# A change to a kernel

A Trainium2 kernel in Tile for eight cores. Each change is traced through the code before it is run; then its result is given, and at the end why.

## The inputs

From the reference program:

~~~python
kernel_name = 'mk_cond_resid_d4_seqx_r4_5d671f'
~~~

The reference program's inputs, by name, type and shape, before any split over the cores:

~~~text
x: bfloat16 [128, 64, 1024]
cond_128: bfloat16 [128, 128]
fside_S_0: bfloat16 [64]
L0_cond_weight: bfloat16 [64, 16, 9]
L0_cond_c_weight: bfloat16 [64, 128]
L1_cond_W0: bfloat16 [128, 128]
L1_cond_b0: bfloat16 [128]
L1_cond_W1: bfloat16 [128, 128]
L1_cond_b1: bfloat16 [128]
L1_cond_W2: bfloat16 [128, 8]
L1_cond_b2: bfloat16 [8]
L1_cond_weight: bfloat16 [8, 64, 64, 1]
L1_cond_bias_k: bfloat16 [8, 64]
L2_cond_W0: bfloat16 [128, 128]
L2_cond_b0: bfloat16 [128]
L2_cond_W1: bfloat16 [128, 128]
L2_cond_b1: bfloat16 [128]
L2_cond_W2: bfloat16 [128, 8]
L2_cond_b2: bfloat16 [8]
L2_cond_weight: bfloat16 [8, 64, 64, 1]
L2_cond_bias_k: bfloat16 [8, 64]
L3_cond_W0: bfloat16 [128, 128]
L3_cond_b0: bfloat16 [128]
L3_cond_W1: bfloat16 [128, 128]
L3_cond_b1: bfloat16 [128]
L3_cond_W2: bfloat16 [128, 8]
L3_cond_b2: bfloat16 [8]
L3_cond_weight: bfloat16 [8, 64, 64, 1]
L3_cond_bias_k: bfloat16 [8, 64]
~~~

## The kernel

This version passes the check below.

~~~python
import ml_dtypes
import numpy as np
import concourse.bass as bass
from concourse import libnrt, mybir
from concourse.libnrt import PhysicalAddress
BF = mybir.dt.bfloat16
F32 = mybir.dt.float32
ACTF = mybir.ActivationFunctionType
ALU = mybir.AluOpType
AX = mybir.AxisListType
ENG = mybir.EngineType
L = 1024
NP = 8
NS = 16
R8 = ("core_a", "core_b", "hbm")
def input_shard_spec():
    return {"x": (R8, None, None), "cond_128": (R8, None)}
C_ID, C_ME, C_MH, C_SEL, C_END = 0, 128, 136, 152, 256
def _consts():
    p = np.arange(128)
    t = np.zeros((128, C_END))
    t[:, C_ID : C_ID + 128] = np.eye(128)
    t[:, C_ME : C_ME + 8] = p[:, None] // 16 == np.arange(8)[None, :]
    t[:, C_MH : C_MH + 16] = p[:, None] % 16 == np.arange(16)[None, :]
    t[:, C_SEL : C_SEL + 48] = p[:, None] == np.arange(48)[None, :] // 16
    return t.astype(ml_dtypes.bfloat16)
def _bc(ap, dims):
    return bass.AP(ap.tensor, ap.offset, [list(ap.ap[0])] + [list(d) for d in dims])
def kernel(tc, ins, outs):
    nc = tc.nc
    table = nc.inline_tensor(_consts(), name="ktable")
    with (
        tc.tile_pool(name="sb", bufs=1) as sb,
        tc.tile_pool(name="ps", bufs=1, space=bass.MemoryType.PSUM) as ps,
        tc.manual_schedule(engines={ENG.PE, ENG.Activation, ENG.DVE, ENG.SP, ENG.Pool}),
    ):
        _body(tc, nc, ins, outs[0], table, sb, ps)
def _body(tc, nc, ins, out, table, sb, ps):
    x = ins["x"]
    W = lambda l, n: ins["L%d_cond_%s" % (l + 1, n)]
    cores = list(range(8))
    S, A, G, V = nc.sync, nc.scalar, nc.gpsimd, nc.vector
    mm = nc.tensor.matmul
    cst = sb.tile([128, C_END], BF, name="cst")
    cond = sb.tile([16, 128], BF, name="cond")
    w0 = sb.tile([128, 3, 128], BF, name="w0")
    w1 = sb.tile([128, 3, 128], BF, name="w1")
    w2 = sb.tile([128, 3, 8], BF, name="w2")
    brow = sb.tile([128, 264], BF, name="brow")
    fcol = sb.tile([128, 1], BF, name="fcol")
    cw = sb.tile([64, 16, 9], BF, name="cw")
    ccw = sb.tile([64, 128], BF, name="ccw")
    wn = sb.tile([64, 8, 64], BF, name="wn")
    w23 = sb.tile([128, 2, 256], BF, name="w23")
    bkx = sb.tile([128, 3, 64], BF, name="bkx")
    xs = [sb.tile([128, L + 8], BF, name="xs%d" % p) for p in range(NP)]
    xd = lambda p: x[2 * p : 2 * p + 2].rearrange("s c l -> (s c) l")
    h1p = sb.tile([128, 3, 48], BF, name="h1p")
    ee = sb.tile([128, 8, 16], BF, name="ee")
    dg = sb.tile([128, 48], BF, name="dg")
    dummy = sb.tile([1, 1], F32, name="dummy")
    zero = sb.tile([128, 128], BF, name="zero")
    V.memset(zero[:], 0.0)
    V.memset(dummy[:], 0.0)
    V.memset(brow[:], 0.0)
    V.memset(bkx[:], 0.0)
    V.memset(h1p[:], 0.0)
    V.memset(ee[:], 0.0)
    V.memset(dg[:], 0.0)
    for p in range(NP):
        V.memset(xs[p][:, 0:4], 0.0)
        V.memset(xs[p][:, L + 4 : L + 8], 0.0)
    A.activation(dummy[:], dummy[:], ACTF.Gelu)
    def lb(eng, l, which):
        c0, c1 = {"b0": (0, 128), "b1": (128, 256), "b2": (256, 264)}[which]
        eng.dma_start(out=brow[l : l + 1, c0:c1], in_=W(l, which)[:].unsqueeze(0))
    def lw(eng, l, which):
        t = {"W0": w0, "W1": w1, "W2": w2}[which]
        eng.dma_start(out=t[:, l, :], in_=W(l, which)[:, :])
    def lbk(eng, l):
        t = bkx[:, l]
        dst = bass.AP(t.tensor, t.offset, [[t.ap[0][0] * 16, 8], [1, 64]])
        eng.dma_start(out=dst, in_=W(l, "bias_k")[:, :])
    def lx(eng, p):
        eng.dma_start(out=xs[p][:, 4 : L + 4], in_=xd(p))
    S.dma_start(out=cond[:], in_=ins["cond_128"][:, :])
    S.dma_start(out=cst[:], in_=table[:, :])
    G.dma_start(out=cw[:], in_=ins["L0_cond_weight"][:, :, :])
    for l in range(3):
        lw(S, l, "W0")
        lb(G, l, "b0")
    lw(S, 0, "W1")
    lw(S, 1, "W1")
    lx(S, 0)
    lw(S, 2, "W1")
    lb(S, 2, "b1")
    lb(G, 0, "b1")
    lb(G, 1, "b1")
    lb(G, 0, "b2")
    lw(S, 0, "W2")
    lw(S, 1, "W2")
    lw(G, 2, "W2")
    lb(S, 2, "b2")
    lb(G, 1, "b2")
    S.dma_start(out=wn[:], in_=W(0, "weight")[:, :, :, 0].rearrange("k o i -> o k i"))
    for l in (1, 2):
        S.dma_start(out=w23[:, l - 1], in_=W(l, "weight")[:, :, :, 0].rearrange("k (h l) i -> (k h) (l i)", h=16))
    G.dma_start(out=ccw[:], in_=ins["L0_cond_c_weight"][:, :])
    lx(G, 1)
    fs = ins["fside_S_0"][:]
    S.dma_start(out=fcol[:], in_=bass.AP(fs.tensor, fs.offset, [[0, 2], [1, 64], [1, 1]]))
    for l in range(3):
        lbk(G, l)
    for p in range(2, NP - 2):
        lx(S, p)
    ident = cst[:, C_ID : C_ID + 128]
    sel = cst[:, C_SEL : C_SEL + 48]
    def bank(tag):
        return ps.tile([128, 512], F32, tag=tag, name=tag, bufs={"f": 4, "cv": 3, "m": 1}[tag])
    pd = bank("cv")
    def warm(n, cols=512):
        for _ in range(n):
            mm(pd[:, 0:cols], lhsT=zero[:], rhs=_bc(zero[:], [[0, cols // 128], [1, 128]]), start=True, stop=True)
    cT = sb.tile([128, NS], BF, name="cT")
    h0 = sb.tile([128, 48], BF, name="h0")
    warm(5)
    pc = bank("f")
    mm(pc[:, 0:16], lhsT=cond[:], rhs=cst[0:16, C_ID : C_ID + 16], start=True, stop=True)
    V.tensor_copy(cT[:], pc[:, 0:16])
    warm(1)
    ex = sb.tile([64, 9, 2, 64], BF, name="ex")
    wc = sb.tile([128, 9, 64], BF, name="wc")
    cwv = cw[:]
    for k0, k1 in ((0, 5), (5, 9)):
        V.tensor_tensor(
            ex[:, k0:k1, 0].rearrange("p k (g c) -> p k g c", g=4),
            bass.AP(cwv.tensor, cwv.offset + k0, [list(cwv.ap[0]), [1, k1 - k0], [0, 4], [9, 16]]),
            _bc(cst[0:64, C_ME : C_ME + 4], [[0, k1 - k0], [1, 4], [0, 16]]),
            op=ALU.mult,
        )
    V.tensor_tensor(ex[:, 4, 0], ex[:, 4, 0], cst[0:64, C_ID : C_ID + 64], op=ALU.add)
    V.tensor_copy(ex[:, :, 1], ex[:, :, 0])
    def mlp(w, src, b, fill):
        ph = bank("f")
        for l in range(3):
            mm(ph[:, 16 * l : 16 * l + 16], lhsT=w[:, l, :], rhs=src(l), start=l == 0, stop=False, skip_group_check=True)
            fill(l)
        mm(ph[:, 0:48], lhsT=b, rhs=sel, start=False, stop=True, skip_group_check=True)
        return ph
    ph = mlp(w0, lambda l: cT[:], brow[:, 0:128], lambda l: warm(1, (512, 384, 128)[l]))
    A.activation(h0[:], ph[:, 0:48], ACTF.Gelu)
    for k0, k1 in ((0, 5), (5, 9)):
        pt = bank("cv")
        for k in range(k0, k1):
            mm(
                pt[:, 64 * (k - k0) : 64 * (k - k0) + 64],
                lhsT=ex[:, k].rearrange("p d c -> p (d c)"),
                rhs=cst[0:64, C_ID : C_ID + 64],
                start=True,
                stop=True,
            )
        n = k1 - k0
        V.tensor_copy(wc[:, k0:k1], pt[:, 0 : 64 * n].rearrange("p (k o) -> p k o", k=n))
    ys = [sb.tile([128, 512], BF, name="ys%d" % n) for n in range(NS)]
    res = [sb.tile([128, L], BF, name="res%d" % p) for p in range(NP)]
    cf = sb.tile([128, NS], F32, name="cf")
    cvb = {}
    cp = lambda eng: A.copy if eng is A else V.tensor_copy
    def conv(p, k0, k1):
        if k0 == 0:
            cvb[p] = [bank("cv"), bank("cv")]
        for k in range(k0, k1):
            for s, j in ((0, 0), (1, 1), (0, 1), (1, 0)):
                h = slice(64 * s, 64 * s + 64)
                mm(
                    cvb[p][s][64 * j : 64 * j + 64, :],
                    lhsT=wc[h, k, :],
                    rhs=xs[p][h, 512 * j + k : 512 * j + k + 512],
                    start=k == 0,
                    stop=k == 8,
                )
    def cevac(p, s, eng):
        cp(eng)(ys[2 * p + s][:], cvb[p][s][:])
    def bevac0(s):
        A.activation(ys[s][:], cvb[0][s][:], ACTF.Identity, bias=cf[:, s : s + 1])
    ph1 = mlp(w1, lambda l: h0[:, 16 * l : 16 * l + 16], brow[:, 128:256], lambda l: None)
    A.activation(_bc(h1p[:], [[64, 3], [1, 16]]), ph1[:, 0:48].rearrange("p (l n) -> p l n", l=3), ACTF.Gelu)
    conv(0, 0, 4)
    pl = bank("f")
    for l in (0, 1, 2):
        mm(pl[0:48, 0:8], lhsT=h1p[:, l, :], rhs=w2[:, l, :], start=l == 0, stop=False)
    mm(pl[0:48, 0:8], lhsT=sel, rhs=brow[:, 256:264], start=False, stop=True)
    conv(0, 4, 8)
    nmax = sb.tile([48, 1], F32, name="nmax")
    ssum = sb.tile([48, 1], F32, name="ssum")
    rsum = sb.tile([48, 1], F32, name="rsum")
    V.tensor_reduce(nmax[:], pl[0:48, 0:8], axis=AX.X, op=ALU.max, negate=True)
    A.activation(ee[0:48], _bc(pl[0:48, 0:8], [[1, 8], [0, 16]]), ACTF.Exp, bias=nmax[:], accum_out=ssum[:])
    pm = bank("m")
    ccT = sb.tile([128, 64], BF, name="ccT")
    mm(pm[:, 0:64], lhsT=ccw[:], rhs=cst[0:64, C_ID : C_ID + 64], start=True, stop=True)
    wt = sb.tile([128, 4, 64], BF, name="wt")
    wnv = wn[:]
    pt = bank("f")
    for lo in range(4):
        mm(
            pt[:, 64 * lo : 64 * lo + 64],
            lhsT=bass.AP(wnv.tensor, wnv.offset + lo, [list(wnv.ap[0]), [4, 128]]),
            rhs=cst[0:64, C_ID : C_ID + 64],
            start=True,
            stop=True,
        )
    A.copy(wt[:].rearrange("p a o -> p (a o)"), pt[:, 0:256])
    V.reciprocal(rsum[:], ssum[:])
    V.tensor_scalar(dg[0:48, :], cst[0:48, C_ID : C_ID + 48], rsum[:], 16.0, op0=ALU.mult, op1=ALU.mult)
    V.tensor_copy(ccT[:], pm[:, 0:64])
    pa = bank("f")
    mm(pa[:, 0:48], lhsT=ee[:].rearrange("p k h -> p (k h)"), rhs=dg[:], start=True, stop=True)
    conv(0, 8, 9)
    for h in (0, 64):
        mm(pm[h : h + 64, 64:80], lhsT=ccT[:], rhs=cT[:], start=True, stop=True)
    pas = sb.tile([128, 48], BF, name="pas")
    b1 = sb.tile([64, NS, 64], BF, name="b1")
    b2t = sb.tile([64, NS, 64], BF, name="b2t")
    b3t = sb.tile([64, NS, 64], BF, name="b3t")
    pr = sb.tile([64, NS, 64], BF, name="pr")
    mb = sb.tile([128, NS, 64], BF, name="mb")
    bm = sb.tile([64, 2, NS], BF, name="bm")
    ob = sb.tile([128, NP], F32, name="ob")
    cb = sb.tile([64, NS], BF, name="cb")
    class Chain:
        def __init__(self, n0, c, split=False):
            self.split = split
            self.n0, self.c, self.w = n0, c, 64 * c
            self.att = sb.tile([128, 3, 16, c], BF, name="att%d" % n0)
        def attg(self, src, l0=0, l1=3):
            n0, c, nl = self.n0, self.c, l1 - l0
            V.tensor_tensor(
                self.att[:, l0:l1],
                _bc(cst[:, C_MH : C_MH + 16], [[0, nl], [1, 16], [0, c]]),
                _bc(src[:, 16 * l0 + n0 : 16 * l0 + n0 + 1], [[16, nl], [0, 16], [1, c]]),
                op=ALU.mult,
            )
        def place(self, l):
            return getattr(self, "MAB"[l])
        def agg(self, *ls, seed=True):
            for l in ls:
                t = bank("f")
                setattr(self, "MAB"[l], t)
                if seed:
                    mm(
                        t[0:64, 0 : self.w],
                        lhsT=ident[:, 0:64],
                        rhs=_bc(cst[:, C_ID : C_ID + 1], [[1, 4], [4, 16], [0, self.c]]),
                        start=True,
                        stop=False,
                        skip_group_check=True,
                    )
            g = 16 * self.c
            for l in ls:
                for lo in range(4):
                    mm(
                        self.place(l)[0:64, g * lo : g * lo + g],
                        lhsT=w23[:, l - 1, 64 * lo : 64 * lo + 64] if l else wt[:, lo, :],
                        rhs=self.att[:, l].rearrange("p h n -> p (h n)"),
                        start=not seed,
                        stop=not seed or lo == 3,
                        skip_group_check=True,
                    )
        def aevac(self, l, eng, add=False):
            dst = {0: b1, 1: b2t, 2: b3t}[l][:, self.n0 : self.n0 + self.c, :].rearrange("p n (h l) -> p n h l", h=16)
            src = _bc(self.place(l)[0:64, 0:1], [[1, self.c], [self.c, 16], [16 * self.c, 4]])
            if not add:
                cp(eng)(dst, src)
            else:
                V.tensor_tensor(dst, src, _bc(cst[0:64, C_ID : C_ID + 1], [[0, self.c], [4, 16], [1, 4]]), op=ALU.add)
        def spot(self, i):
            if self.split:
                return (self.A, self.M)[i], self.w
            return None, self.w + 64 * i
        def qmm(self):
            for i in range(self.c):
                n = self.n0 + i
                t, o = self.spot(i)
                d = (t or self.A)[0:64, o : o + 64]
                if self.split:
                    mm(d, lhsT=b2t[:, n, :], rhs=cst[0:64, C_ID : C_ID + 64], start=True, stop=False, skip_group_check=True)
                mm(d, lhsT=b2t[:, n, :], rhs=b1[:, n, :], start=not self.split, stop=True, skip_group_check=True)
        def mmm(self):
            for i in range(self.c):
                n = self.n0 + i
                t, o = self.spot(i)
                o += 64 * self.split
                for d in range(2):
                    mm((t or self.M)[64 * d : 64 * d + 64, o : o + 64], lhsT=pr[:, n, :], rhs=b3t[:, n, :], start=True, stop=True, skip_group_check=True)
        def _pevac(self, dst, bank, h, o, eng):
            if self.split:
                for i in range(2):
                    cp(eng)(dst[:, self.n0 + i, :], self.spot(i)[0][0:h, self.w + o : self.w + o + 64])
            else:
                cp(eng)(
                    dst[:, self.n0 : self.n0 + self.c, :],
                    bank[0:h, self.w : 2 * self.w].rearrange("p (n o) -> p n o", n=self.c),
                )
        def qevac(self, eng):
            self._pevac(pr, self.A, 64, 0, eng)
        def mevac(self, eng):
            self._pevac(mb, self.M, 128, 64, eng)
        def bias2(self):
            a, b = self.n0, self.n0 + self.c
            mm(pm[0:64, 112 + a : 112 + b], lhsT=bkx[:, 1, :], rhs=pas[:, 16 + a : 16 + b], start=True, stop=False, skip_group_check=True)
            for n in range(a, b):
                mm(pm[0:64, 112 + n : 113 + n], lhsT=b2t[:, n, :], rhs=bm[:, 0, n : n + 1], start=False, stop=True, skip_group_check=True)
            c = self.c // 2
            o = 128 + self.n0
            for s in range(2):
                v = pas[:, 32 + self.n0 + s : 32 + self.n0 + s + 1]
                mm(pm[64 * s : 64 * s + 64, o : o + c], lhsT=bkx[:, 2, :], rhs=_bc(v, [[2, c]]), start=True, stop=False, skip_group_check=True)
        def b2evac(self, eng):
            cp(eng)(bm[:, 1, self.n0 : self.n0 + self.c], pm[0:64, 112 + self.n0 : 112 + self.n0 + self.c])
        def bias3(self):
            self._cols(b3t, bm[:, 1], self.split)
        def bias1(self):
            self._cols(mb, cb, True)
        def _cols(self, st, v, stop):
            o = 128 + self.n0
            for i in range(self.c):
                n, s = self.n0 + i, i % 2
                d = pm[64 * s : 64 * s + 64, o + i // 2 : o + i // 2 + 1]
                mm(d, lhsT=st[0:64, n, :], rhs=v[:, n : n + 1], start=False, stop=stop, skip_group_check=True)
        def bevac(self, eng):
            c = self.c // 2
            cp(eng)(ob[:, self.n0 // 2 : self.n0 // 2 + c], pm[:, 128 + self.n0 : 128 + self.n0 + c])
    fb = {}
    def final(p):
        fb[p] = [bank("f"), bank("f")]
        for j in range(2):
            for s in range(2):
                h = slice(64 * j, 64 * j + 64)
                n = 2 * p + s
                mm(fb[p][j][64 * s : 64 * s + 64, :], lhsT=mb[h, n, :], rhs=ys[n][h, :], start=True, stop=True)
    def fevac(p, j, eng, a=0, b=512):
        dst, src = res[p][:, 512 * j + a : 512 * j + b], fb[p][j][:, a:b]
        if eng is A:
            A.activation(dst, src, ACTF.Identity, bias=ob[:, p : p + 1])
        else:
            V.tensor_scalar(dst, src, ob[:, p : p + 1], None, op0=ALU.add)
    def fevac4(p):
        for a in (0, 256):
            fevac(p, 0, V, a, a + 256)
            fevac(p, 1, A, a, a + 256)
    c0, c1, c2 = Chain(0, 2, split=True), Chain(2, 2), Chain(4, 4)
    c0.attg(pa, 0, 2)
    c0.attg(pa, 2, 3)
    V.tensor_copy(pas[:], pa[:, 0:48])
    V.tensor_tensor(cf[:], pm[:, 64:80], _bc(fcol[:], [[0, 16]]), op=ALU.add)
    c0.agg(1, 0, seed=False)
    c0.aevac(1, V, add=True)
    c0.aevac(0, A)
    mm(pm[0:64, 96:112], lhsT=bkx[:, 0, :], rhs=pas[:, 0:16], start=True, stop=True)
    c0.agg(2, seed=False)
    V.tensor_copy(bm[:, 0], pm[0:64, 96:112])
    c0.aevac(2, V, add=True)
    bevac0(0)
    c0.qmm()
    c0.bias2()
    c0.qevac(V)
    bevac0(1)
    c0.b2evac(V)
    c0.mmm()
    c0.mevac(V)
    V.tensor_copy(cb[:], cf[0:64])
    conv(1, 0, 1)
    c0.bias3()
    c0.bevac(V)
    c1.attg(pas)
    fb[0] = [[bank("f"), bank("f")], [bank("f"), bank("f")]]
    for b in range(2):
        for j in range(2):
            for s in range(2):
                h = slice(64 * j, 64 * j + 64)
                mm(
                    fb[0][j][b][64 * s : 64 * s + 64, 0:256],
                    lhsT=mb[h, s, :],
                    rhs=ys[s][h, :].rearrange("p (i b c) -> p i b c", b=2, c=128)[:, :, b],
                    start=True,
                    stop=True,
                    skip_group_check=True,
                )
    for i in range(4):
        for b, eng in ((0, V), (1, A)):
            dst, src = res[0][:, 256 * i + 128 * b : 256 * i + 128 * b + 128], fb[0][i // 2][b][:, 128 * (i % 2) : 128 * (i % 2) + 128]
            if eng is A:
                A.activation(dst, src, ACTF.Identity, bias=ob[:, 0:1])
            else:
                last = V.tensor_scalar(dst, src, ob[:, 0:1], None, op0=ALU.add)
    for arm in tc.SwitchCoreId([ENG.SP], n=128):
        for p in (NP - 2, NP - 1):
            d = S.dma_start(out=xs[p][:, 4 : L + 4], in_=xd(p))
            if arm.logical % 8:
                tc.add_manual_dep(d.ins, last.ins.name, mybir.DependencyInfo(mybir.DependencyClass.Sync, mybir.DependencyReason.DATA), reason="load behind the first sends")
    conv(1, 1, 4)
    c1.agg(1, 0)
    c1.aevac(1, V)
    c1.aevac(0, A)
    conv(1, 4, 5)
    c1.qmm()
    c1.agg(2)
    c1.qevac(V)
    c2.attg(pas)
    c1.aevac(2, A)
    conv(1, 5, 8)
    c1.mmm()
    c1.mevac(V)
    conv(1, 8, 9)
    cevac(1, 0, A)
    cevac(1, 1, V)
    c1.bias2()
    c1.b2evac(A)
    c2.agg(1, 0)
    c2.aevac(1, V)
    c2.aevac(0, A)
    c1.bias3()
    c1.bias1()
    c1.bevac(V)
    final(1)
    fevac4(1)
    conv(2, 0, 3)
    c2.qmm()
    c2.bias2()
    c2.agg(2)
    c2.qevac(V)
    c2.b2evac(V)
    c2.aevac(2, A)
    conv(2, 3, 6)
    c2.mmm()
    c2.mevac(V)
    c2.bias3()
    conv(2, 6, 9)
    c2.bias1()
    cevac(2, 0, A)
    cevac(2, 1, V)
    c2.bevac(V)
    chains = {4: (8, 4), 6: (12, 4)}
    for p in range(3, NP):
        c = Chain(*chains[p]) if p in chains else None
        if c:
            c.attg(pas)
        if p == 3:
            final(2)
            fevac4(2)
            conv(p, 0, 3)
        else:
            conv(p, 0, 3)
            final(p - 1)
            fevac(p - 1, 0, V)
            fevac(p - 1, 1, A)
        if c:
            c.agg(1, 0)
            c.aevac(1, V)
            c.aevac(0, A)
        conv(p, 3, 5)
        if c:
            c.qmm()
            c.bias2()
            c.agg(2)
            c.qevac(V)
            c.b2evac(V)
            c.aevac(2, A)
        conv(p, 5, 7)
        if c:
            c.mmm()
            c.mevac(V)
            c.bias3()
        conv(p, 7, 9)
        if c:
            c.bias1()
            c.bevac(V)
        cevac(p, 0, A)
        cevac(p, 1, V)
    final(NP - 1)
    fevac(NP - 1, 0, V)
    fevac(NP - 1, 1, A)
    land = [sb.tile([128, 7, L], BF, name="land%d" % p) for p in range(NP)]
    ov = out.rearrange("(r p s) c l -> p (s c) r l", r=8, p=NP)
    near, far, rest = (1, 4), (4, 8), (1, 8)
    qs = [(a, a + 256) for a in (0, 512, 256, 768)]
    hs = [(0, 512), (512, L)]
    pieces = [(0, [(a, a + 256)], side) for a in (0, 256, 512, 768) for side in (near, far)]
    pieces += [(1, [qs[0]], rest), (1, [qs[1]], rest), (1, qs[2:], rest)]
    pieces += [(2, qs[:2], rest), (2, qs[2:], rest)]
    pieces += [(3, [h], rest) for h in hs] + [(p, [(0, L)], rest) for p in (4, 5, 6, 7)]
    owns = {0: [0], 8: [1], 10: [2], 13: [3], 15: [4, 5], 17: [6], 18: [7]}
    with tc.collective(replica_groups=[cores], shared_outs=[t[:] for t in land], sems=len(pieces)) as cc:
        for arm in tc.SwitchCoreId([ENG.Pool, ENG.SP], n=128):
            rank = arm.logical % 8
            base = arm.logical - rank
            phys = [libnrt.logical_to_physical_core_id(base + r, arm.node_id_4, trn_type="TRN2") for r in range(8)]
            masks = [libnrt.get_dma_mask_from_physical(phys[r], phys[0]) for r in range(8)]
            root = PhysicalAddress.from_phys(phys[0], node_id=arm.node_id_4)
            if rank:
                for i, (p, cols, (r0, r1)) in enumerate(pieces):
                    for a, b in cols if r0 <= rank < r1 else []:
                        cc.remote_dma(
                            land[p][:, rank - 1, a:b],
                            res[p][:, a:b],
                            remote_sem=cc.sems[i],
                            pid=root.pnc,
                            routing_id=root.rid,
                            dma_engine_mask=masks[rank],
                        )
            else:
                cc.wait_entry_barrier(synchronizes=[t[:] for t in land])
                def own(p):
                    for a, b in hs if p >= 5 else [(0, L)]:
                        nc.sync.dma_start(out=ov[p, :, 0, a:b], in_=res[p][:, a:b])
                def remote(i):
                    p, cols, (r0, r1) = pieces[i]
                    n = sum(bin(masks[r]).count("1") for r in range(r0, r1)) * len(cols)
                    v = [land[p][:, r0 - 1 : r1 - 1, a:b] for a, b in cols]
                    cc.wait_inc(cc.sems[i], n, acquire=v)
                    for (a, b), t in zip(cols, v):
                        nc.sync.dma_start(out=ov[p, :, r0:r1, a:b], in_=t)
                for i in range(len(pieces)):
                    for p in owns.get(i, []):
                        own(p)
                    remote(i)
~~~

## The check

Each version is built for the chip and then run in the instruction-level simulator with its race detector on. The run must end, and the outputs must be finite and agree with the reference within bounds. A version can fail by a data race, a semaphore race, a deadlock, NaN or inf, wrong values, a read of memory that it has not written, or a refusal by the build. The simulator fills memory that was never written with NaN and refuses most reads of bytes that still belong to an earlier tile. Tile gives a tile its slot at its first write; tiles of one tag take their slots in the order in which the code first writes them, while other ready work may be reordered; a deadlock over slots is found when the kernel is built.

## Change 1, to the kernel above

~~~diff
--- before.py
+++ after.py
@@ -374,22 +374,29 @@
     c0.bias3()
     c0.bevac(V)
     c1.attg(pas)
-    fb[0] = [[bank("f"), bank("f")], [bank("f"), bank("f")]]
+    fb0 = [bank("f") for _ in range(4)]
+    def final0(b, c, blocks):
+        for s in range(2):
+            j = blocks[0] // 4
+            h = slice(64 * j, 64 * j + 64)
+            o, n = 128 * (blocks[0] % 4), len(blocks)
+            mm(
+                fb0[b][64 * s : 64 * s + 64, c : c + 128 * n],
+                lhsT=mb[h, s, :],
+                rhs=_bc(ys[s][h, o : o + 1], [[256, n], [1, 128]]),
+                start=True,
+                stop=True,
+                skip_group_check=True,
+            )
+    final0(0, 0, [0])
+    final0(1, 0, [1])
     for b in range(2):
-        for j in range(2):
-            for s in range(2):
-                h = slice(64 * j, 64 * j + 64)
-                mm(
-                    fb[0][j][b][64 * s : 64 * s + 64, 0:256],
-                    lhsT=mb[h, s, :],
-                    rhs=ys[s][h, :].rearrange("p (i b c) -> p i b c", b=2, c=128)[:, :, b],
-                    start=True,
-                    stop=True,
-                    skip_group_check=True,
-                )
+        final0(2 + b, 0, [2 + b])
+        final0(2 + b, 128, [4 + b, 6 + b])
     for i in range(4):
         for b, eng in ((0, V), (1, A)):
-            dst, src = res[0][:, 256 * i + 128 * b : 256 * i + 128 * b + 128], fb[0][i // 2][b][:, 128 * (i % 2) : 128 * (i % 2) + 128]
+            dst = res[0][:, 256 * i + 128 * b : 256 * i + 128 * b + 128]
+            src = fb0[2 * (i > 0) + b][:, 128 * max(i - 1, 0) : 128 * max(i - 1, 0) + 128]
             if eng is A:
                 A.activation(dst, src, ACTF.Identity, bias=ob[:, 0:1])
             else:
~~~

### Trace

1. The diff has one hunk, in four parts.
 - Allocation: `fb[0] = [[...],[...]]` becomes `fb0 = [bank("f") for _ in range(4)]`. Tag "f", four tiles of [128, 512] F32, one bank each, with `bufs` 4.
 - The new `final0(b, c, blocks)` issues two matmuls (s = 0, 1) into `fb0[b]` at partitions 64*s, columns from c.
 - The calls place block 0 in bank 0, block 1 in bank 1, and blocks 2+b, 4+b and 6+b in bank 2+b.
 - The evacuation of `res[0]` takes its source from `fb0[2 * (i > 0) + b]` at column 128*max(i-1, 0). The `dst` expression is the same, only on its own line.

2. Names and slots. Does anything still read `fb[0]`? `final(p)` and `fevac` are called for p = 1..7 only, and the old readers were in the replaced loop, so nothing does. First writes come in the order fb0[0], fb0[1], fb0[2], fb0[3], which is also the order of allocation. The count of "f" tiles is four before and after. The next "f" tiles are the two of `c1.agg(1, 0)`, written after all evacuations are traced; they take slots that `V.tensor_scalar` and `A.activation` free, and neither evacuation depends on `c1`. No slot cycle is visible.

3. Indices of the moving operand. `_bc(ys[s][h, o : o + 1], [[256, n], [1, 128]])` keeps the partition entry of 64 rows and its offset.
 - [0]: j = 0, o = 0, n = 1, columns 0..127.
 - [1]: j = 0, o = 128, columns 128..255.
 - [2] and [3]: j = 0, o = 256 and 384, columns 256..383 and 384..511.
 - [4, 6]: j = 1, o = 0, n = 2, columns 0..127 and 256..383 of the upper half.
 - [5, 7]: j = 1, o = 128, columns 128..255 and 384..511.
 The last element is 511 of a 512-wide tile, so nothing leaves the row. `mb[h, s, :]` is taken on the same 64 partitions as the moving operand.

4. Indices of the evacuation, where output block 2i+b goes to `res[0]` columns 256*i+128*b.
 - i = 0: bank b, columns 0..127, holding block b.
 - i = 1: bank 2+b, columns 0..127, holding block 2+b.
 - i = 2: bank 2+b, columns 128..255, holding block 4+b.
 - i = 3: bank 2+b, columns 256..383, holding block 6+b.
 Every source column was written for both s, so all 128 partitions are covered. The arithmetic values agree with the old mapping, and no unwritten column is read.

5. Do the `start=True` flags damage anything? In bank 2 the matmul of [4, 6] clears the written-bits that the matmul of [2] set. The Trainium skill's PSUM page states that only bits are cleared, not data, and no later matmul accumulates there. The values in columns 0..127 survive that clear. This closes.

6. Readers against writers of one bank. VectorE reads columns 0..127 of fb0[2] at i = 1, while TensorE also writes columns 128..383 of it. All those matmuls are traced earlier, and Tile serialises two different engines on one bank of a tensor. VectorE alone reads banks 0 and 2, ScalarE alone banks 1 and 3. No conflict between those engines appears.

7. Now TensorE against itself. Which row tile does each matmul use? With operands on partitions `h = slice(64 * j, 64 * j + 64)`, the array rows are 0..63 for j = 0 and 64..127 for j = 1. In issue order for bank 2:
 - `final0(2, 0, [2])`, s = 0: rows 0..63, output partitions 0..63, columns 0..127.
 - the same, s = 1: rows 0..63, output partitions 64..127.
 - `final0(2, 128, [4, 6])`, s = 0: rows 64..127, output partitions 0..63, columns 128..383.
 - the same, s = 1: rows 64..127, output partitions 64..127.
 Bank 3 repeats this with [3] and [5, 7]. So both row tiles write one bank, and in the same quadrants.

8. Does anything order them? All four are on the TensorE queue with no other engine between; no data passes from the first pair to the second, since the columns are disjoint, and between TensorE instructions that write one tile Tile adds no semaphore wait. Queue order is then all there is. The Trainium skill's TensorE page describes matmuls in differing tiles running concurrently, with starts about 4 ns apart, while 128 columns take about 53 ns at the warm clock and more when cold. The matmul at rows 64..127 for partitions 0..63 uses array cells apart from those of the first two. It can therefore start while the first is still writing partitions 0..63 of the same bank.

9. Is that overlap allowed, given disjoint columns? The PSUM page states that different row tiles cannot access one bank at the same time, that software must synchronise them, and that two such writes into one bank × quadrant raise a collision. Disjoint columns do not help, because a bank in a partition is one RAM. Tile gives two TensorE instructions queue order only, which is not enough across row tiles.

10. Was it so before? The old loop wrote `fb[0][j][b]`, with j choosing the bank and also the row tile: each bank saw one row tile. `conv` likewise sends rows 64*s only to `cvb[p][s]`, and `final` sends rows 64*j only to `fb[p][j]`. The change breaks that pairing in banks 2 and 3. Banks 0 and 1 hold only j = 0 and stay clean.

11. Remaining places. `last` is still the VectorE evacuation of i = 3, so the manual dependency of the late loads names an existing instruction. `ob`, `mb` and `ys[0:2]` are written earlier by `c0.bevac`, `c0.mevac` and `bevac0`. Matmul outputs reach at most 384 columns, inside one bank. The build has no evident reason to refuse.

12. Weighing: indexing, slots, written-bits and evacuation hold. The one fault is the unordered pair of row tiles in banks 2 and 3, which is present in the issued order itself and is the kind of bank conflict a race detector looks for. The forecast is a data race on PSUM, reported at the [4, 6] matmuls after [2]; the remaining doubt is whether the detector models row tiles.

Verdict before the run: it fails with a data race (chance of passing: 10 in 100).

### Result

The version failed with a data race.

~~~text
concourse.bass_interp.WorkerRaceCondition: Worker process crashed during simulation: 1 (exit code 1), 2 (exit code 1), 3 (exit code 1), 4 (exit code 1), 5 (exit code 1), 6 (exit code 1), 7 (exit code 1), 8 (exit code 1)
Worker 1 raised bass_rust.PsumBankConflict: PSUM bank conflict (core 0): PE WRITE(f_391) and the earlier PE WRITE(f_391) both use PSUM bank 4, partitions 0-31, and nothing orders them: the earlier instruction is PE instruction #224 and engine PE is only synchronized with PE instructions through #202. PSUM collision: two Tensor Engine matmuls from different row tiles (stationary operands at SBUF partitions 0 and 64, tiling mode 64x64) write the same PSUM bank quadrant (partitions 0-63 and 0-63) without ordering. The PE array runs different row tiles of one tiling mode concurrently; on trn2 this [cut]
Prior Instruction I-397 :  PE Matmult out=[dt.float32@f_391_set:[[512, 64], [1, 128]]] in=[dt.bfloat16@ys0_226_set+256:[[512, 64], [1, 128]], dt.bfloat16@mb_327_set:[[1024, 64], [1, 64]]] start_tensor_calc=True stop_tensor_calc=True tile_size=(64, 64) tile_position=(0, 0) ldweights=False  layer=timed_kernel
Current Instruction I-399 :  PE Matmult out=[dt.float32@f_391_set+128:[[512, 64], [1, 256]]] in=[dt.bfloat16@ys0_226_set+32768:[[512, 64], [256, 2], [1, 128]], dt.bfloat16@mb_327_set+65536:[[1024, 64], [1, 64]]] start_tensor_calc=True stop_tensor_calc=True tile_size=(64, 64) tile_position=(64, 0) ldweights=False  layer=timed_kernel
Prior Instruction Traceback:
File "kernel.py", line 37, in kernel
_body(tc, nc, ins, outs[0], table, sb, ps)
File "kernel.py", line 394, in _body
final0(2 + b, 0, [2 + b])
File "kernel.py", line 383, in final0
mm(
~~~

## Trying a fix

Steps 7 to 9 found this fault. I-397 is `final0(2 + b, 0, [2 + b])` at tile position (0, 0), and I-399 is the [4, 6] matmul at (64, 0), in the same f_391, bank 4. Bank 3 of `fb0` repeats it. Each bank needs one row tile.

~~~diff
--- before.py
+++ after.py
@@ -392,10 +392,12 @@
     final0(1, 0, [1])
     for b in range(2):
-        final0(2 + b, 0, [2 + b])
-        final0(2 + b, 128, [4 + b, 6 + b])
+        final0(2 + b, 0, [4 + b, 6 + b])
     for i in range(4):
+        if i == 1:
+            for b in range(2):
+                final0(b, 128, [2 + b])
         for b, eng in ((0, V), (1, A)):
             dst = res[0][:, 256 * i + 128 * b : 256 * i + 128 * b + 128]
-            src = fb0[2 * (i > 0) + b][:, 128 * max(i - 1, 0) : 128 * max(i - 1, 0) + 128]
+            src = fb0[2 * (i // 2) + b][:, 128 * (i % 2) : 128 * (i % 2) + 128]
             if eng is A:
                 A.activation(dst, src, ACTF.Identity, bias=ob[:, 0:1])
~~~

Banks 0 and 1 now take only rows 0..63, banks 2 and 3 only rows 64..127, so no bank sees two row tiles. Blocks 0 and 1 keep their short first matmuls. Blocks 2 and 3 are issued after those evacuations and wait for them. That wait is the new risk, but the evacuations need only earlier matmuls, so no cycle appears. There are still four "f" tiles, and every column read is written. Chance of passing: 92 in 100.

The patched version passed the check.

The run confirms that one row tile per bank in `fb0` passes the check; the patched version was not run on a chip. The patch cures the fault in both banks. It gives up part of the change's layout and an overlap: the matmuls of blocks 2 and 3 wait for the evacuations of blocks 0 and 1. "Each bank needs one row tile" is too strong: two row tiles may share a bank if something orders them.

## Why change 1 failed

The rule comes from the Trainium skill's PSUM page: TensorE matmuls from different row tiles may not write one bank at the same time, and software must order them. The passing kernel needed no such order here, because `fb[0][j][b]` let `j` choose both the row half and the bank. A chip could be harmed too, though this version was not run on one: that page measured error 1004 at 4 or more fp32 columns per matmul, and these write 128 and 256.

The trace in hindsight. The forecast was right. Step 7 decided it by listing the rows behind each write to bank 2. Step 9 supplied the rule, and step 10 showed that `fb[0][j][b]` had kept the row tiles apart. The recounted columns (0..127 and 128..383), the last element 511 and the four "f" tiles hold. The result settles the doubt left in step 12: the detector does model row tiles. The failing run did not reach the bank 3 pair, and the patched version removes it along with the pair in bank 2.

To carry over. When matmul outputs are repacked into fewer or differently shared PSUM banks, list for each bank the start partitions of the stationary operands that write it. Two row tiles of one tiling mode in one bank and quadrant need an ordering, even when their columns are disjoint.
